# Perceiver block: cross-attention, rotary self-attention and routed expert feed-forward layers

A Trainium2 kernel in raw Bass, and a series of changes to it. Each change is traced through the code, then its result is given.

The sync engine streams weight, key and value units into `raw`, a ring of `RING = 4` slots. For each unit the scalar engine copies a float32r part into `hi`, the vector engine subtracts it into `lo`, and the tensor engine combines hi and lo parts to keep precision. After the two attention stages, each expert item builds a list of up to `CAP = 256` tokens, gathers their rows by indirect DMA on the Pool queue, and transposes them on the tensor engine. Eight gate/up steps alternate between two PSUM banks, `silu`, `h_hi` and `h_lo` carry the hidden values, and the down products go to `Y_BANK`, from which the scalar engine writes scaled rows into `y` for a scatter-add into `out_d`. On the scalar, vector and tensor engines seven items run in a `Fori` loop, the eighth follows it, and further items run in a loop counted at run time; semaphore counts that grow with the item number order the engines.

## The inputs

The reference program's inputs, by name, type and shape:

~~~text
x: float32 [8, 64, 1024]
ctx_2048: float32 [8, 1601, 1024]
mask_BxSx4224_bf0: bool [8, 64, 2112]
L0_xattn_wq: float32 [1024, 1024]
L0_xattn_wk: float32 [1024, 1024]
L0_xattn_wv: float32 [1024, 1024]
L0_xattn_wo: float32 [1024, 1024]
L0_attn_w_qkv: float32 [3072, 1024]
L0_attn_w_out: float32 [1024, 1024]
L0_ffn_Wg: float32 [8, 1024, 1024]
L0_ffn_Wu: float32 [8, 1024, 1024]
L0_ffn_Wd: float32 [8, 1024, 1024]
L0_ffn_Wr: float32 [1024, 8]
L0_ffn_temperature: float32 [1]
~~~

## The kernel

This version passes the check below. Parts that the changes do not touch are left out, as marked.

~~~python
import concourse.bass as bass
from concourse import mybir
from contextlib import ExitStack
F32 = mybir.dt.float32
F32R = mybir.dt.float32r
BF16 = mybir.dt.bfloat16
I32 = mybir.dt.int32
ALU = mybir.AluOpType
ACT = mybir.ActivationFunctionType
AX = mybir.AxisListType
P = 128
B, QL, D, KV = 8, 64, 1024, 1601
C = D // P
TOK = B * QL
TT = TOK // P
H, DH = 16, 64
NE, F = 8, 1024
HALF = 512
UNIT = 2048
RING = 4
AHEAD = RING - 1
KFULL = 3 * HALF
KREM = KV - KFULL
KTAIL = KREM + 1
KEYS = KV + QL
NCH = 14
EPS = 1e-5
U_Q, U_K, U_V = 0, 4, 8
U_KEYS0 = 12
PER_BATCH = 14
U_WO = U_KEYS0 + B * PER_BATCH
U_QKV = U_WO + 4
U_WOUT = U_QKV + 12
U_FFN = U_WOUT + 4
PER_EXPERT = 12
W_FFN = U_FFN - B * PER_BATCH
O_LN1 = 0
O_QK = O_LN1 + 8
O_V = O_QK + 16
O_WO = O_V + 8
O_LN2 = O_WO + 8
O_QKV = O_LN2 + 8
O_WOUT = O_QKV + 24
O_LN3 = O_WOUT + 8
O_FFN = O_LN3 + 8
CAP = 256
NT = CAP // P
ITEMS = 2 * NE
assert NT * P == CAP and 2 * CAP == TOK
ROPE = 3 * DH
LIST = 5
ROUTE = CAP + NE + NE * NE + 3 * TT
SCALE = 1.0 / 32.0
HEAD_SCALE = 0.125
CENTER = 0.36787944117144233
LOWER = 0.21231792754821915
UPPER = 0.5
def released():
    silent, table = 0, []
    def unit(sem, value):
        nonlocal silent
        if sem is None:
            silent += 1
            sem, value = "unit_used", silent
        table.append((sem, value))
    def projection(base, groups):
        for g in range(groups):
            unit(None, 0)
            unit("out_ready", base + 4 * (g + 1))
# ... lines 70 to 89 left out
class Steps:
    def __init__(self, engine, sem):
        self.engine, self.sem, self.n, self.k, self.i, self.per = engine, sem, 0, 0, 0, 0
    def done(self, ins):
        ins.then_inc(self.sem, 1)
        self.k += 1
    def wait(self):
        self.engine.wait_ge(self.sem, self.n + self.k + self.per * self.i)
    def loop(self, i, per):
        self.n, self.k, self.i, self.per = self.n + self.k, 0, i, per
    def end(self, turns):
        assert self.k == self.per, (self.k, self.per)
        self.n, self.k, self.i, self.per = self.n + self.per * turns, 0, 0, 0
def perceiver_block(nc, x_d, ctx_d, keys_d, tail_d, w_d, wr_d, temp_d, ident_d, rope_d, route_d, count_d, out_d):
    with ExitStack() as ctx:
        def sb(name, shape, dt=F32):
            return ctx.enter_context(nc.sbuf_tensor(name, shape, dt))
        def sem(name):
            return ctx.enter_context(nc.semaphore(name))
        new_k_d = nc.dram_tensor("new_keys_t", (P, C, TOK), F32).ap()
        x_mid_d = nc.dram_tensor("x_mid", (P, TT * D), F32).ap()
        new_v_d = nc.dram_tensor("new_values", (TOK, D), F32).ap()
        x_norm_d = nc.dram_tensor("x_norm", (TOK, D), F32).ap()
        ps = ctx.enter_context(nc.psum_tensor("ps", [P, 8, HALF], F32))
# ... lines 114 to 182 left out
        ho_hi = sem("ho_hi")
        ho_split = sem("ho_split")
        wr_hi_done = sem("wr_hi_done")
        wr_split = sem("wr_split")
        logits_ready = sem("logits_ready")
        logits_out = sem("logits_out")
        logits_turned = sem("logits_turned")
        z_ready = sem("z_ready")
        ez_ready = sem("ez_ready")
        dist_ready = sem("dist_ready")
        edist_ready = sem("edist_ready")
        silu_done = sem("silu_done")
        rope_loaded = sem("rope_loaded")
        route_loaded = sem("route_loaded")
        count_loaded = sem("count_loaded")
        member_ready = sem("member_ready")
        rank_ready = sem("rank_ready")
        counts_ready = sem("counts_ready")
        routed = sem("routed")
        x_norm_stored = sem("x_norm_stored")
        sel_built = sem("sel_built")
        list_summed = sem("list_summed")
        list_ready = sem("list_ready")
        target_ready = sem("target_ready")
        gathered = [sem(f"gathered{n}") for n in range(NT)]
# ... lines 208 to 210 left out
        gu_ready = sem("gu_ready")
        h_split = sem("h_split")
        y_ready = sem("y_ready")
        y_done = sem("y_done")
        scattered = sem("scattered")
        pool_passed = sem("pool_passed")
        meta_ready = sem("meta_ready")
        with ExitStack() as phase:
            def pb(name, shape, dt=F32):
                return phase.enter_context(nc.sbuf_tensor(name, shape, dt))
            qs = pb("qs", [P, 2, C, P], F32R)
            pt = pb("pt", [P, NCH, P], F32R)
            S = pb("scores", [P, 2, KEYS])
            lorow = pb("lorow", [QL, 2, HALF])
            olo = pb("olo", [QL, D])
            O = pb("attended", [QL, D])
# ... lines 227 to 230 left out
            wr_raw = pb("wr_raw", [P, C, NE])
            temp = small[:, 14, 31:32]
        with ExitStack() as phase:
            qk = pb("qk", [P, TT, 2 * D])
# ... lines 235 to 237 left out
            heads = pb("heads", [P, 3, H])
            rope_c = pb("rope_c", [P, ROPE])
            cos_t, sin_t, mask_t = (rope_c[:, j * DH:(j + 1) * DH] for j in range(3))
            hmx, hsum, hinv = (heads[:, j, :] for j in range(3))
            rope_a, rope_b = sc[:, 0, :].rearrange("p (s n) -> p s n", s=2), sc[:, 1, :].rearrange("p (s n) -> p s n", s=2)
            xn2 = sc[:, :, :]
        with ExitStack() as phase:
            with ExitStack() as early:
                def eb(name, shape, dt=F32):
                    return early.enter_context(nc.sbuf_tensor(name, shape, dt))
                rows = eb("rows", [P, NT, D])
                y = eb("y", [P, NT, D])
                sel = eb("sel", [P, TT, CAP], BF16)
                token_w = eb("token_w", [P, TT, ITEMS, LIST], BF16)
                item_list = eb("item_list", [P, TT, LIST], BF16)
                listed = eb("listed", [P, NT, LIST])
                slot_token = eb("slot_token", [P, NT])
                slot_w = eb("slot_w", [P, NT])
                source = eb("source", [P, NT], I32)
                target = eb("target", [P, 2, NT], I32)
                target_w = eb("target_w", [P, NT])
            pb("qk_space", [P, TT, 2 * D])
            h_hi = pb("h_hi", [P, C, CAP], F32R)
            h_lo = pb("h_lo", [P, C, CAP], F32R)
            count_c = pb("count_c", [P, 2 * P])
            earlier, ones = count_c[:, 0:P], count_c[:, P:2 * P]
            route_c = pb("route_c", [P, ROUTE])
            places = route_c[:, 0:CAP]
            expert_ids = route_c[:, CAP:CAP + NE]
            earlier_expert = route_c[:, CAP + NE:CAP + NE + NE * NE]
            token_id, token_p, token_t = (route_c[:, CAP + NE + NE * NE + j * TT:CAP + NE + NE * NE + (j + 1) * TT]
                                          for j in range(3))
        logits_t = xq[0:NE, TT * D:TT * D + TOK]
        silu = xq[:, TT * D:TT * D + 2 * CAP].rearrange("p (s n) -> p s n", s=2)
        xg = act_hi
        def xn_rows(n, t):
            if n == 2 and t >= 2:
                return qkt[:, :, :].rearrange("p (s c) n -> p s (c n)", s=2)[:, t - 2, :]
            return (xn1 if n == 0 else xn2)[:, t % 2, :]
        v = x
        free = released()
        release = {"gu_ready": gu_ready, "y_ready": y_ready, "out_ready": out_ready, "unit_used": unit_used,
                   "s_ready": s_ready, "o_ready": o_ready}
        assert len(free) == U_FFN + NE * PER_EXPERT
        block = ctx.enter_context(nc.Block())
        @block.sync
        def _(sp):
            def load(k, src, per=0, i=0, dst=None):
                if k >= RING:
                    sp.wait_ge(lo_done, k - RING + 1 + per * i)
                sp.dma_start(raw[:, k % RING, :] if dst is None else dst, src).then_inc(landed[k % RING], 16)
            def load_keys(k, b, per=0, i=0, first=False):
                for u in range(6):
                    load(k + u, keys_d[b, u], per, i)
# ... lines 292 to 297 left out
            def load_values(k, b, per=0, i=0):
                for u in range(6):
                    load(k + u, ctx_d[b, 2 * P * u:2 * P * (u + 1), :].rearrange("(j p) d -> p j d", p=P), per, i,
                         raw[:, (k + u) % RING, :].rearrange("p (j d) -> p j d", j=2))
                load(k + 6, ctx_d[b, KFULL:KV, :], per, i, raw[0:KREM, (k + 6) % RING, 0:D])
                sp.dma_start(raw[0:QL, (k + 6) % RING, D:2 * D],
                             new_v_d[bass.ds(b * QL, QL), :]).then_inc(new_landed, 16)
# ... lines 305 to 336 left out
        def _(pool):
# ... lines 338 to 361 left out
            pool.dma_start(out_d.rearrange("(t p) d -> p t d", p=P), x[:, :, :]).then_inc(scattered, 16)
            def gather(e):
                pool.wait_ge(list_ready, e + 1)
                pool.sem_inc(pool_passed, 1)
                pool.wait_ge(x_norm_stored, 16 * TT)
                for n in range(NT):
                    pool.indirect_dma_start(rows[:, n, :], None, x_norm_d,
                                            bass.IndirectOffsetOnAxis(ap=source[:, n:n + 1], axis=0))\
                        .then_inc(gathered[n], 16)
            def scatter(e):
                for g in range(2):
                    for n in range(NT):
                        pool.wait_ge(y_done, 4 * e + (2 * g + n + 2))
                        pool.sem_inc(pool_passed, 1)
                        pool.wait_ge(scattered, 16)
                        pool.indirect_dma_start(out_d.rearrange("t (g d) -> (t g) d", g=2),
                                                bass.IndirectOffsetOnAxis(ap=target[:, g, n:n + 1], axis=0),
                                                y[:, n, g * HALF:(g + 1) * HALF], None, compute_op=ALU.add)\
                            .then_inc(scattered, 16)
            gather(0)
            for e in range(NE):
                if e + 1 < NE:
                    gather(e + 1)
                scatter(e)
            pool.wait_ge(scattered, 64 * NE + 16)
            pool.wait_ge(meta_ready, 1)
            more = pool.value_load(meta[0:1, 0:1], min_val=0, max_val=NE)
            with pool.If(more > 0):
                with pool.Fori(0, more) as j:
                    gather(j + NE)
                    scatter(j + NE)
                    pool.wait_ge(scattered, 64 * j + (64 * (NE + 1) + 16))
        TURN_BANK = 2
        LIST_BANK = 5
        Y_BANK = (6, 2)
        LN_BANK = (4, 0, 4)
        KEY_LAST, VALUE_LAST = "keys", "values"
        def part(buf, k, kind):
            if kind == KEY_LAST:
                return buf[:, k % RING, 0:C * (KTAIL + QL)]
            if kind == VALUE_LAST:
                return buf[0:KREM, k % RING, :]
            return buf[:, k % RING, :]
        def kind_of(pos):
            return {6: KEY_LAST, 13: VALUE_LAST}.get(pos % PER_BATCH)
        @block.scalar
        def _(act):
            def split(k, per=0, i=0, kind=None, used=None):
                act.wait_ge(landed[k % RING], 16 * (per // RING) * i + 16 * (k // RING + 1))
                if kind:
                    b2 = (k - U_KEYS0 - 6) // 7
                    act.wait_ge(new_landed, 16 * (b2 + 1) + 16 * (per // 7) * i)
                if used:
                    act.wait_ge(*used)
                elif k >= RING:
                    name, value = free[k - RING + per]
                    grows = free[k - RING + 2 * per][1] - value
                    act.wait_ge(release[name], grows * i + (value - grows) if per else value)
                act.activation(part(hi, k, kind), part(raw, k, kind), ACT.Copy).then_inc(hi_done, 1)
            def norm(n, base, after=lambda t: None):
                for t in range(TT):
                    act.wait_ge(stats_ready, TT * n + t + 1)
                    act.activation(std[:, t:t + 1], mv[:, t, 1:2], ACT.Sqrt, bias=eps[:, 0:1]).then_inc(std_ready, 1)
                for j in range(2 * TT):
                    t, h = j // 2, j % 2
                    act.wait_ge(out_ready, base + j + 1)
                    act.activation(act_hi[:, 4 * h:4 * h + 4, t * P:(t + 1) * P],
                                   ps[:, LN_BANK[n] + j % 4, :].rearrange("p (c n) -> p c n", c=4),
                                   ACT.Copy).then_inc(ln_hi, 1)
                    if h:
                        after(t)
            def first_units(t):
                if t > 0:
                    split(t - 1)
            act.wait_ge(eps_set, 1)
            norm(0, O_LN1, first_units)
            act.wait_ge(router_loaded, 16)
            act.activation(wr_hi[:, :, :], wr_raw[:, :, :], ACT.Copy).then_inc(wr_hi_done, 1)
            for k in range(U_Q, U_KEYS0):
                split(k + AHEAD)
            def q_hi(s, b, i=0):
                if s >= 2:
                    act.wait_ge(s_ready, 4 * (s - 1) + 8 * i)
                act.activation(qs[:, s % 2, :, 0:QL], q[:, b, :, :], ACT.Copy).then_inc(q_hi_done, 1)
            def score_rows(s, j, i=0):
                n = 4 * s + j
                w = HALF if j < 3 else KTAIL + QL
                act.wait_ge(s_ready, n + 1 + 8 * i)
                if n >= 2:
                    act.wait_ge(s_evac, n - 1 + 8 * i)
                act.activation(lorow[:, j % 2, 0:w], ps[QL:P, j, 0:w], ACT.Copy).then_inc(lorow_ready, 1)
            def exps(s, i=0):
                act.wait_ge(negmax_ready, s + 1 + 2 * i)
                act.activation(S[0:QL, s % 2, :], S[0:QL, s % 2, :], ACT.Exp, bias=nb[:, s % 2:s % 2 + 1], scale=SCALE,
                               accum_out=sums[:, s % 2:s % 2 + 1]).then_inc(p_ready, 1)
            def ot_hi(s, b, i=0):
                act.wait_ge(ot_ready, s + 1 + 2 * i)
                act.activation(act_hi[:, :, bass.ds(b * QL, QL)], ps[:, 6, :].rearrange("p (c n) -> p c n", c=C),
                               ACT.Copy).then_inc(ot_hi_done, 1)
            def step(s, i=0, loop=False, nxt=True):
                per = 2 * PER_BATCH if loop else 0
                k0 = U_KEYS0 + 7 + PER_BATCH * s
                for pos in range(0 if nxt else 7, PER_BATCH):
# ... lines 465 to 475 left out
                    if pos == (4 if nxt else 7):
                        if not nxt:
                            ot_hi(s - 1, s - 1)
                        for h, (a, e) in enumerate(((0, 8), (8, NCH))):
                            act.wait_ge(pt_ready, 2 * s + h + 1 + 4 * i)
                            act.activation(pt[:, a:e, 0:QL],
                                           ps[:, 4 + h, 0:(e - a) * QL].rearrange("p (k n) -> p k n", n=QL),
                                           ACT.Copy).then_inc(pt_hi_done, 1)
                    if pos == 10 and nxt:
                        exps(s + 1, i)
                    if pos == 8 and nxt:
                        q_hi(s + 2, 2 * i + (s + 2), i)
                    if pos == 13:
                        act.wait_ge(o_ready, s + 1 + 2 * i)
                        act.activation(olo[:, :], ps[QL:P, 6:8, :].rearrange("p a n -> p (a n)"),
                                       ACT.Copy).then_inc(olo_ready, 1)
                if not nxt:
                    split(k + AHEAD)
# ... lines 494 to 513 left out
            def heads_t(t):
                for w in range(2):
                    act.wait_ge(tq_ready, 2 * t + w + 1)
                    act.activation(qkt[:, C * w:C * (w + 1), :].rearrange("p c n -> p (c n)"),
                                   ps[:, 2 * w:2 * w + 2, :].rearrange("p a n -> p (a n)"),
                                   ACT.Copy).then_inc(tq_evac, 1)
            def heads_exp(t):
                act.wait_ge(hs_shifted, t + 1)
                act.activation(sc[:, t % 2, :], sc[:, t % 2, :], ACT.Exp).then_inc(hs_exp, 1)
            act.activation(small[:, 14, 30:31], eps[:, :], ACT.Exp)
            heads_t(0)
            heads_t(1)
            heads_exp(0)
            for t in range(TT):
                act.wait_ge(hpt_ready, t + 1)
                for a in range(2):
                    for b in range(2):
                        heads_a = pth[b * QL:(b + 1) * QL, :, :].rearrange("p (m a) n -> p m a n", a=2)[:, :, a, :]
                        act.activation(heads_a, ps[a * QL:(a + 1) * QL, 0:2, :].rearrange("p k (j n) -> p (k j) n", n=P)
                                       [:, :, b * QL:(b + 1) * QL], ACT.Copy).then_inc(hpt_evac, 1)
                if t + 1 < TT:
                    heads_exp(t + 1)
                act.wait_ge(ho_ready, t + 1)
                act.activation(act_hi[:, :, t * P:(t + 1) * P].rearrange("p c (b n) -> p b c n", b=2),
                               ps[:, 6:8, :].rearrange("p b (c n) -> p b c n", c=C), ACT.Copy).then_inc(ho_hi, 1)
                if t + 2 < TT:
                    heads_t(t + 2)
            for k in range(U_WOUT, U_FFN):
                split(k + AHEAD)
            norm(2, O_LN3)
            act.activation(small[:, 14, 29:30], eps[:, :], ACT.Exp).then_inc(y_done, 1)
            act.wait_ge(logits_ready, 1)
            act.activation(logits_t, ps[0:NE, 0, 0:TOK], ACT.Copy).then_inc(logits_out, 1)
            act.wait_ge(z_ready, 1)
            act.activation(small[:, 1, :], small[:, 0, :], ACT.Exp, scale=-1.0).then_inc(ez_ready, 1)
            act.wait_ge(dist_ready, 1)
            act.activation(small[:, 5, :], small[:, 4, :], ACT.Exp, scale=-1.0 / 0.1).then_inc(edist_ready, 1)
            act.activation(small[:, 6, :], small[:, 4, :], ACT.Exp, scale=-1.0 / 0.3).then_inc(edist_ready, 1)
            def turned_hi(e):
                for b in range(4):
                    act.wait_ge(rows_turned, 4 * e + (b + 1))
                    act.activation(xg[:, 2 * b:2 * b + 2, 0:CAP],
                                   ps[:, TURN_BANK + b, :].rearrange("p (c n) -> p c n", c=2),
                                   ACT.Copy).then_inc(xg_hi, 1)
            def item(e, u0, first, more):
                if first:
                    for k in range(AHEAD):
                        split(u0 + k, PER_EXPERT, e)
                    turned_hi(e)
                for k in range(PER_EXPERT):
                    if more or k + AHEAD < PER_EXPERT:
                        split(u0 + k + AHEAD, PER_EXPERT, e, used=(gu_ready, 8 * e + 1) if k == 0 else None)
                    if k < 8:
                        act.wait_ge(gu_ready, 8 * e + (k + 1))
                        act.activation(silu[:, k % 2, :], ps[:, k % 2, 0:CAP], ACT.Silu).then_inc(silu_done, 1)
                    if k == 7 and more:
                        turned_hi(e + 1)
                    if k in (9, 11):
                        g = (k - 9) // 2
                        act.wait_ge(target_ready, e + 1)
                        for n in range(NT):
                            act.wait_ge(y_ready, 4 * e + (2 * g + n + 1))
                            act.activation(y[:, n, g * HALF:(g + 1) * HALF], ps[:, Y_BANK[g] + n, :], ACT.Copy,
                                           scale=target_w[:, n:n + 1]).then_inc(y_done, 1)
            turned_hi(0)
            with act.Fori(0, NE - 1) as e:
                item(e, U_FFN, False, True)
            item(NE - 1, U_FFN, False, False)
            act.wait_ge(meta_ready, 1)
            more = act.value_load(meta[0:1, 0:1], min_val=0, max_val=NE)
            with act.If(more > 0):
                with act.Fori(0, more) as j:
                    item(j + NE, U_FFN, True, False)
        @block.vector
        def _(dve):
            steps = Steps(dve, dve_step)
            def split(k, per=0, i=0, kind=None):
                dve.wait_ge(hi_done, k + 1 + per * i)
                dve.tensor_tensor(part(lo, k, kind), part(raw, k, kind), part(hi, k, kind),
                                  ALU.subtract).then_inc(lo_done, 1)
            def norm(n, base, rows, after=lambda t: None):
                def normalise(t):
                    dve.wait_ge(std_ready, TT * n + t + 1)
                    steps.done(dve.reciprocal(rstd[:, t:t + 1], std[:, t:t + 1]))
                    steps.wait()
                    if t >= 2 and n < 2:
                        dve.wait_ge(out_ready, base + 2 * (t - 2) + 2)
                    dve.tensor_scalar(xn_rows(n, t), x[:, t, :], mv[:, t, 0:1], rstd[:, t:t + 1],
                                      ALU.subtract, ALU.mult).then_inc(xn_ready, 1)
                def transposed_lo(t):
                    for h in range(2):
                        j = 2 * t + h
                        to = (slice(None), slice(4 * h, 4 * h + 4), slice(t * P, (t + 1) * P))
                        dve.wait_ge(ln_hi, 2 * TT * n + j + 1)
                        dve.tensor_tensor(act_lo[to], ps[:, LN_BANK[n] + j % 4, :].rearrange("p (c n) -> p c n", c=4),
                                          act_hi[to], ALU.subtract).then_inc(evacuated, 1)
                for t in range(TT):
                    rows(t)
                    for h in range(2):
                        steps.done(dve.bn_stats(stats[:, t, h, :], x[:, t, h * HALF:(h + 1) * HALF]))
                    steps.wait()
                    dve.bn_aggr(mv[:, t, :], stats[:, t, :, :].rearrange("p h n -> p (h n)")).then_inc(stats_ready, 1)
                    if t in (1, 2) or (n == 2 and t == 3):
                        normalise(t - 1)
                if n == 2:
                    normalise(3)
                for t in range(TT):
                    transposed_lo(t)
                    if n < 2 and t < 2:
                        normalise(2 + t)
                    after(t)
            dve.memset(eps[:, :], EPS).then_inc(eps_set, 1)
            def first_units(t):
                if t > 0:
                    split(t - 1)
# ... lines 629 to 654 left out
            def q_lo(s, b, i=0):
                dve.wait_ge(q_hi_done, s + 1 + 2 * i)
                dve.tensor_tensor(qs[:, s % 2, :, QL:P], q[:, b, :, :], qs[:, s % 2, :, 0:QL],
                                  ALU.subtract).then_inc(q_split, 1)
            def score_add(s, j, i=0):
# ... lines 660 to 665 left out
                dve.tensor_tensor(S[0:QL, s % 2, at:at + w], ps[0:QL, j, 0:w], lorow[:, j % 2, 0:w],
                                  ALU.add).then_inc(s_evac, 1)
            def row_max(s, i=0):
                dve.wait_ge(s_evac, 4 * s + 4 + 8 * i)
                steps.done(dve.tensor_reduce(mx[:, s % 2:s % 2 + 1], S[0:QL, s % 2, :], AX.X, ALU.max))
                steps.wait()
                dve.tensor_scalar(nb[:, s % 2:s % 2 + 1], mx[:, s % 2:s % 2 + 1], -SCALE, None,
                                  ALU.mult).then_inc(negmax_ready, 1)
            def ot_lo(s, b, i=0):
                dve.wait_ge(ot_hi_done, s + 1 + 2 * i)
                dve.tensor_tensor(act_lo[:, :, bass.ds(b * QL, QL)], ps[:, 6, :].rearrange("p (c n) -> p c n", c=C),
                                  act_hi[:, :, bass.ds(b * QL, QL)], ALU.subtract).then_inc(ot_split, 1)
            def step(s, i=0, loop=False, nxt=True):
                per = 2 * PER_BATCH if loop else 0
                k0 = U_KEYS0 + 7 + PER_BATCH * s
                for pos in range(0 if nxt else 7, PER_BATCH):
# ... lines 682 to 704 left out
                    if pos == 13:
                        dve.wait_ge(olo_ready, s + 1 + 2 * i)
                        dve.tensor_tensor(O[:, :], ps[0:QL, 6:8, :].rearrange("p a n -> p (a n)"), olo[:, :],
                                          ALU.add).then_inc(o_evac, 1)
                        steps.done(dve.reciprocal(rinv[:, s % 2:s % 2 + 1], sums[:, s % 2:s % 2 + 1]))
                        dve.wait_ge(o_evac, s + 1 + 2 * i)
# ... lines 711 to 732 left out
            def residual(u0, base, first_bank, n, ln_base):
                def add(g, t):
                    dve.wait_ge(out_ready, base + g * TT + t + 1)
                    to = x[:, t, g * HALF:(g + 1) * HALF]
                    dve.tensor_tensor(to, ps[:, (first_bank + 4 * g) % 8 + t, :], to, ALU.add).then_inc(evacuated, 1)
                def rows(t):
                    add(1, t)
                    dve.wait_ge(evacuated, base + TT + t + 1)
# ... lines 741 to 752 left out
            def rope(g, t, i):
# ... lines 754 to 765 left out
                steps.wait()
                dve.tensor_tensor(qk[:, t, bass.ds(i * D + g * HALF, HALF)], a, b, ALU.add).then_inc(evacuated, 1)
            with dve.Fori(0, 2) as i:
                steps.loop(i, 24)
# ... lines 770 to 784 left out
            def heads_scores(t):
                dve.wait_ge(hs_ready, t + 1)
                s3 = sc[:, t % 2, :].rearrange("p (h n) -> p h n", n=DH)
                dve.scalar_tensor_tensor(out=s3, in0=ps[:, 4:6, :].rearrange("p a (c n) -> p (a c) n", n=DH),
                                         scalar=HEAD_SCALE, in1=mask_t.unsqueeze(1).to_broadcast([P, H, DH]),
                                         op0=ALU.mult, op1=ALU.add).then_inc(hs_used, 1)
                dve.wait_ge(hs_used, t + 1)
                steps.done(dve.tensor_reduce(hmx, s3, AX.X, ALU.max))
# ... lines 793 to 804 left out
            def heads_out(t):
                dve.wait_ge(ho_hi, t + 1)
                to = [a[:, :, t * P:(t + 1) * P].rearrange("p c (b n) -> p b c n", b=2) for a in (act_lo, act_hi)]
                dve.tensor_tensor(to[0], ps[:, 6:8, :].rearrange("p b (c n) -> p b c n", c=C), to[1],
                                  ALU.subtract).then_inc(ho_split, 1)
# ... lines 810 to 818 left out
            def sm(j):
                return small[:, j, :]
            def sm3(j):
                return small[:, j, :].rearrange("p (t e) -> p t e", e=NE)
            def dep(ins):
                steps.done(ins)
                steps.wait()
# ... lines 826 to 852 left out
            dep(dve.scalar_tensor_tensor(out=sm(13), in0=sm(11), scalar=2.0, in1=sm(6),
                                         op0=ALU.is_lt, op1=ALU.mult))
            def normalised(j, at):
                dep(dve.tensor_reduce(small[:, 14, at:at + TT], sm3(j), AX.X, ALU.add))
                dep(dve.tensor_scalar(small[:, 14, at:at + TT], small[:, 14, at:at + TT], 1e-8, None, ALU.max))
# ... lines 858 to 871 left out
            def three_parts(items):
                w, rest = item_w[:, :, items], item_slot[:, :, items]
                dep(dve.tensor_copy(token_w[:, :, items, 2], w))
                dep(dve.tensor_tensor(rest, w, token_w[:, :, items, 2], ALU.subtract))
                dep(dve.tensor_copy(token_w[:, :, items, 3], rest))
                dep(dve.tensor_tensor(token_w[:, :, items, 4], rest, token_w[:, :, items, 3], ALU.subtract))
# ... lines 878 to 891 left out
            def build_list(e, of, later=True):
                if later:
                    dve.wait_ge(list_summed, e)
                for t in range(TT):
                    dve.tensor_scalar(sel[:, t, :], places, item_slot[:, t, of], None,
                                      ALU.is_equal).then_inc(sel_built, 1)
                dve.tensor_copy(item_list[:, :, :], token_w[:, :, of, :].rearrange("p t a k -> p t (a k)"))\
                   .then_inc(sel_built, 1)
            def take_list(e, later=True):
                dve.wait_ge(list_summed, e + 1)
                dep(dve.tensor_copy(listed[:, :, :], ps[:, LIST_BANK, 0:NT * 8].rearrange("p (n k) -> p n k", k=8)
                                    [:, :, 0:LIST]))
                if later:
                    dve.wait_ge(rows_turned, 4 * e)
                dve.tensor_tensor(source[:, :], listed[:, :, 0], listed[:, :, 1], ALU.add).then_inc(list_ready, 1)
                steps.done(dve.tensor_tensor(slot_token[:, :], listed[:, :, 0], listed[:, :, 1], ALU.add))
                dep(dve.tensor_tensor(slot_w[:, :], listed[:, :, 3], listed[:, :, 4], ALU.add))
                dep(dve.tensor_tensor(slot_w[:, :], slot_w[:, :], listed[:, :, 2], ALU.add))
            def take_target(e):
                dve.wait_ge(scattered, 64 * e + 16)
                for g in range(2):
                    steps.done(dve.tensor_scalar(target[:, g, :], slot_token[:, :], 2.0, float(g), ALU.mult, ALU.add))
                steps.wait()
                dve.tensor_copy(target_w[:, :], slot_w[:, :]).then_inc(target_ready, 1)
# ... lines 916 to 932 left out
            for src, to in ((sm3(5), item_w), (over, item_slot)):
                for t in range(TT):
                    dep(dve.tensor_tensor(both, one, src[:, t:t + 1, :].to_broadcast([P, NE, NE]), ALU.mult))
                    dep(dve.tensor_reduce(to[:, t, NE:ITEMS], both, AX.X, ALU.add))
                if to is item_w:
                    three_parts(slice(NE, ITEMS))
            dep(dve.tensor_tensor(both, one, expert_ids.unsqueeze(1).to_broadcast([P, NE, NE]), ALU.mult))
            dep(dve.tensor_reduce(small[:, 10, 1:NE + 1], both, AX.X, ALU.add))
            dep(dve.tensor_reduce(small[:, 10, 0:1], has, AX.X, ALU.add))
            dve.tensor_copy(meta[:, :], small[:, 10, 0:NE + 1]).then_inc(meta_ready, 1)
            dve.wait_ge(meta_ready, 1)
            def turned_lo(e):
                for b in range(4):
                    dve.wait_ge(xg_hi, 4 * e + (b + 1))
                    dve.tensor_tensor(xg[:, 2 * b:2 * b + 2, CAP:2 * CAP],
                                      ps[:, TURN_BANK + b, :].rearrange("p (c n) -> p c n", c=2),
                                      xg[:, 2 * b:2 * b + 2, 0:CAP], ALU.subtract).then_inc(xg_done, 1)
            def item(e, u0, first, more):
                if first:
                    for k in range(AHEAD):
                        split(u0 + k, PER_EXPERT, e)
                    build_list(e, bass.ds(e, 1))
                    take_list(e)
                    turned_lo(e)
                take_target(e)
                for k in range(PER_EXPERT):
                    if more or k + AHEAD < PER_EXPERT:
                        split(u0 + k + AHEAD, PER_EXPERT, e)
                    if k < 8:
                        dve.wait_ge(silu_done, 8 * e + (k + 1))
                        steps.done(dve.tensor_tensor(silu[:, k % 2, :], ps[:, k % 2, CAP:2 * CAP],
                                                     silu[:, k % 2, :], ALU.mult))
                        steps.wait()
                        steps.done(dve.tensor_copy(h_hi[:, k, :], silu[:, k % 2, :]))
                        steps.wait()
                        dve.tensor_tensor(h_lo[:, k, :], silu[:, k % 2, :], h_hi[:, k, :],
                                          ALU.subtract).then_inc(h_split, 1)
                    if k == 1 and more:
                        build_list(e + 1, bass.ds(e + 1, 1))
                    if k == 3 and more:
                        take_list(e + 1)
                    if k == 7 and more:
                        turned_lo(e + 1)
            turned_lo(0)
            with dve.Fori(0, NE - 1) as e:
                steps.loop(e, 22)
                item(e, U_FFN, False, True)
                steps.end(NE - 1)
            item(NE - 1, U_FFN, False, False)
            more = dve.value_load(meta[0:1, 0:1], min_val=0, max_val=NE)
            with dve.If(more > 0):
                with dve.Fori(0, more) as j:
                    steps.loop(j, 22)
                    item(j + NE, U_FFN, True, False)
                    steps.end(0)
        @block.tensor
        def _(pe):
            def unit_ready(k, per=0, i=0):
                pe.wait_ge(lo_done, k + 1 + per * i)
            def three(out, a_hi, a_lo, b_hi, b_lo, first, last):
                pe.matmul(out, a_hi, b_hi, start=first, stop=False)
                pe.matmul(out, a_hi, b_lo, start=False, stop=False)
                return pe.matmul(out, a_lo, b_hi, start=False, stop=last)
            def norm(n, base, t):
                if n == 0 and t == 0:
                    pe.wait_ge(ident_loaded, 16)
                pe.wait_ge(xn_ready, TT * n + t + 1)
                for h in range(2):
                    j = 2 * t + h
                    if j >= 4 or n > 0:
                        pe.wait_ge(evacuated, base + j - 3 if j >= 4 else base - TT)
                    for c in range(4):
                        ins = pe.transpose(ps[:, LN_BANK[n] + j % 4, c * P:(c + 1) * P],
                                           xn_rows(n, t)[:, (4 * h + c) * P:(4 * h + c + 1) * P], ident)
                    ins.then_inc(out_ready, 1)
            def stationary_unit(k, out, wait, per=0, i=0):
                unit_ready(k, per, i)
                for j in range(2):
# ... lines 1011 to 1015 left out
                    yield ins
            def projection(u0, base, first_bank=4, per=0, i=0, out_per=0, before=lambda half, t: None):
                for g in range(2):
                    bank = (first_bank + 4 * g) % 8
# ... lines 1020 to 1043 left out
                    def bank_free(j):
                        pe.wait_ge(evacuated, O_QK + 2 * k + j - 3 + 8 * i)
# ... lines 1046 to 1070 left out
            def turned(out, rows, after_wait):
                if after_wait:
                    return pe.matmul(out, rows, ident[0:QL, 0:QL], start=True, stop=True)
                return pe.transpose(out, rows, ident[0:QL, 0:QL])
            def turn_o(s, i=0):
                pe.wait_ge(o_norm, s + 1 + 2 * i)
                for c in range(C):
                    ins = turned(ps[:, 6, c * QL:(c + 1) * QL], O[:, c * P:(c + 1) * P], c == 0)
                ins.then_inc(ot_ready, 1)
            def step(s, i=0, loop=False, nxt=True):
                per = 2 * PER_BATCH if loop else 0
                k0 = U_KEYS0 + 7 + PER_BATCH * s
# ... lines 1083 to 1129 left out
            step(7, nxt=False)
            def before_wo(half, t):
                if half == 0 and t == 0:
                    pe.wait_ge(ot_split, B - 2)
# ... lines 1134 to 1138 left out
            projection(U_WO, O_WO, 0, before=before_wo)
            def before_qkv(half, t):
                pe.wait_ge(evacuated, O_LN2 + 2 * t + half + 1)
                if half == 0 and t < 2:
                    norm(1, O_LN2, t + 2)
# ... lines 1144 to 1217 left out
            def list_item(e):
                pe.wait_ge(sel_built, (TT + 1) * e + (TT + 1))
                for n in range(NT):
                    for t in range(TT):
                        ins = pe.matmul(ps[:, LIST_BANK, 8 * n:8 * n + LIST], sel[:, t, n * P:(n + 1) * P],
                                        item_list[:, t, :], start=(t == 0), stop=(t == TT - 1))
                ins.then_inc(list_summed, 1)
            def turn_rows(e):
                pe.wait_ge(list_ready, e + 1)
                for n in range(NT):
                    pe.wait_ge(gathered[n], 16 * e + 16)
                for b in range(4):
                    for c in range(2):
                        for n in range(NT):
                            ins = pe.transpose(ps[:, TURN_BANK + b, c * CAP + n * P:c * CAP + (n + 1) * P],
                                               rows[:, n, (2 * b + c) * P:(2 * b + c + 1) * P], ident)
                    ins.then_inc(rows_turned, 1)
            def item(e, u0, first, more):
                if first:
                    pe.wait_ge(y_done, 4 * e + 1)
                    list_item(e)
                    turn_rows(e)
                pe.wait_ge(xg_done, 4 * e + 4)
                for f in range(8):
                    k = u0 + f
                    unit_ready(k, PER_EXPERT, e)
                    if f >= 2:
                        pe.wait_ge(h_split, 8 * e + (f - 1))
                    elif f == 0:
                        pe.wait_ge(routed, 1)
                    for j in range(2):
                        for c in range(C):
                            at = slice(j * D + c * P, j * D + (c + 1) * P)
                            ins = three(ps[:, f % 2, j * CAP:(j + 1) * CAP], hi[:, k % RING, at], lo[:, k % RING, at],
                                        xg[:, c, 0:CAP], xg[:, c, CAP:2 * CAP], c == 0, c == C - 1)
                    ins.then_inc(gu_ready, 1)
                    if f == 2 and more:
                        list_item(e + 1)
                if more:
                    pe.wait_ge(y_done, 4 * e + 1)
                    turn_rows(e + 1)
                for g in range(2):
                    for half in range(2):
                        k = u0 + 8 + 2 * g + half
                        if g == 0:
                            pe.wait_ge(h_split, 8 * e + 4 * (half + 1))
                        elif half == 0 and more:
                            pe.wait_ge(xg_done, 4 * e + 8)
                        if half == 0:
                            pe.wait_ge(y_done, 4 * e + 1)
                        unit_ready(k, PER_EXPERT, e)
                        for n in range(NT):
                            for c in range(4):
                                cc = 4 * half + c
                                rows_of = slice(n * P, (n + 1) * P)
                                cols = slice(c * HALF, (c + 1) * HALF)
                                ins = three(ps[:, Y_BANK[g] + n, :], h_hi[:, cc, rows_of], h_lo[:, cc, rows_of],
                                            hi[:, k % RING, cols], lo[:, k % RING, cols], cc == 0, cc == C - 1)
                            if half == 1:
                                ins.then_inc(y_ready, 1)
                        if half == 0:
                            ins.then_inc(unit_used, 1)
            list_item(0)
            turn_rows(0)
            with pe.Fori(0, NE - 1) as e:
                item(e, U_FFN, False, True)
            item(NE - 1, U_FFN, False, False)
            pe.wait_ge(meta_ready, 1)
            more = pe.value_load(meta[0:1, 0:1], min_val=0, max_val=NE)
# ... lines 1287 to 1289 left out
def kernel(**inputs):
# ... lines 1291 to 1294 left out
    def stationary(w):
        return w.reshape(C, P, -1, P).transpose(2, 1, 0, 3).reshape(-1, P, D)
    def pairs(a, b):
        return np.stack([a, b], axis=2).reshape(-1, P, UNIT)
    def moving(w):
        return w.reshape(2, 4, P, -1, HALF).transpose(3, 0, 2, 1, 4).reshape(-1, P, UNIT)
# ... lines 1301 to 1346 left out
    args = [nc.dram_tensor(k, v.shape, F32, kind="ExternalInput").ap() for k, v in arrays.items()]
    out = nc.dram_tensor("out", (TOK, D), F32, kind="ExternalOutput").ap()
# ... lines 1349 to 1352 left out
~~~

## The check

Each version is built for the chip and then run in the instruction-level simulator with its race detector on. The run must end, and the outputs must be finite and agree with the reference within bounds. A version can fail by a data race (a PSUM bank conflict among them), a semaphore race, a deadlock, NaN or inf, wrong values, a read of memory that it has not written, or a refusal by the build. The simulator fills memory that was never written with NaN and refuses most reads of bytes that still belong to an earlier tile.

## Change 1, to the kernel above

~~~diff
--- before.py
+++ after.py
@@ -192,6 +192,8 @@
         dist_ready = sem("dist_ready")
         edist_ready = sem("edist_ready")
         silu_done = sem("silu_done")
+        gu_lo_done = sem("gu_lo_done")
+        gu_summed = sem("gu_summed")
         rope_loaded = sem("rope_loaded")
         route_loaded = sem("route_loaded")
         count_loaded = sem("count_loaded")
@@ -247,6 +249,7 @@
                     return early.enter_context(nc.sbuf_tensor(name, shape, dt))
                 rows = eb("rows", [P, NT, D])
                 y = eb("y", [P, NT, D])
+                gu_space = eb("gu_space", [P, 4, 2, CAP])
                 sel = eb("sel", [P, TT, CAP], BF16)
                 token_w = eb("token_w", [P, TT, ITEMS, LIST], BF16)
                 item_list = eb("item_list", [P, TT, LIST], BF16)
@@ -269,6 +272,8 @@
                                           for j in range(3))
         logits_t = xq[0:NE, TT * D:TT * D + TOK]
         silu = xq[:, TT * D:TT * D + 2 * CAP].rearrange("p (s n) -> p s n", s=2)
+        gu_lo = gu_space[:, 0:2, :, :]
+        gu = gu_space[:, 2:4, :, :]
         xg = act_hi
         def xn_rows(n, t):
             if n == 2 and t >= 2:
@@ -391,9 +396,9 @@
                     gather(j + NE)
                     scatter(j + NE)
                     pool.wait_ge(scattered, 64 * j + (64 * (NE + 1) + 16))
-        TURN_BANK = 2
+        TURN_BANK = 4
         LIST_BANK = 5
-        Y_BANK = (6, 2)
+        Y_BANK = (0, 2)
         LN_BANK = (4, 0, 4)
         KEY_LAST, VALUE_LAST = "keys", "values"
         def part(buf, k, kind):
@@ -565,7 +570,10 @@
                         split(u0 + k + AHEAD, PER_EXPERT, e, used=(gu_ready, 8 * e + 1) if k == 0 else None)
                     if k < 8:
                         act.wait_ge(gu_ready, 8 * e + (k + 1))
-                        act.activation(silu[:, k % 2, :], ps[:, k % 2, 0:CAP], ACT.Silu).then_inc(silu_done, 1)
+                        act.activation(gu_lo[:, k % 2, :, :], ps[:, 2 * (k % 2):2 * (k % 2) + 2, CAP:2 * CAP],
+                                       ACT.Copy).then_inc(gu_lo_done, 1)
+                        act.wait_ge(gu_summed, 8 * e + (k + 1))
+                        act.activation(silu[:, k % 2, :], gu[:, k % 2, 0, :], ACT.Silu).then_inc(silu_done, 1)
                     if k == 7 and more:
                         turned_hi(e + 1)
                     if k in (9, 11):
@@ -954,13 +962,18 @@
                     build_list(e, bass.ds(e, 1))
                     take_list(e)
                     turned_lo(e)
-                take_target(e)
+                if first:
+                    take_target(e)
                 for k in range(PER_EXPERT):
                     if more or k + AHEAD < PER_EXPERT:
                         split(u0 + k + AHEAD, PER_EXPERT, e)
                     if k < 8:
+                        dve.wait_ge(gu_lo_done, 8 * e + (k + 1))
+                        dve.tensor_tensor(gu[:, k % 2, :, :], ps[:, 2 * (k % 2):2 * (k % 2) + 2, 0:CAP],
+                                          gu_lo[:, k % 2, :, :], ALU.add).then_inc(gu_summed, 1)
+                        dve.wait_ge(gu_summed, 8 * e + (k + 1))
                         dve.wait_ge(silu_done, 8 * e + (k + 1))
-                        steps.done(dve.tensor_tensor(silu[:, k % 2, :], ps[:, k % 2, CAP:2 * CAP],
+                        steps.done(dve.tensor_tensor(silu[:, k % 2, :], gu[:, k % 2, 1, :],
                                                      silu[:, k % 2, :], ALU.mult))
                         steps.wait()
                         steps.done(dve.tensor_copy(h_hi[:, k, :], silu[:, k % 2, :]))
@@ -969,6 +982,8 @@
                                           ALU.subtract).then_inc(h_split, 1)
                     if k == 1 and more:
                         build_list(e + 1, bass.ds(e + 1, 1))
+                    if k == 3 and not first:
+                        take_target(e)
                     if k == 3 and more:
                         take_list(e + 1)
                     if k == 7 and more:
@@ -1242,14 +1257,16 @@
                     k = u0 + f
                     unit_ready(k, PER_EXPERT, e)
                     if f >= 2:
-                        pe.wait_ge(h_split, 8 * e + (f - 1))
+                        pe.wait_ge(gu_summed, 8 * e + (f - 1))
                     elif f == 0:
                         pe.wait_ge(routed, 1)
                     for j in range(2):
                         for c in range(C):
                             at = slice(j * D + c * P, j * D + (c + 1) * P)
-                            ins = three(ps[:, f % 2, j * CAP:(j + 1) * CAP], hi[:, k % RING, at], lo[:, k % RING, at],
-                                        xg[:, c, 0:CAP], xg[:, c, CAP:2 * CAP], c == 0, c == C - 1)
+                            bank = 2 * (f % 2) + j
+                            pe.matmul(ps[:, bank, :], hi[:, k % RING, at], xg[:, c, :], start=c == 0, stop=False)
+                            ins = pe.matmul(ps[:, bank, 0:CAP], lo[:, k % RING, at], xg[:, c, 0:CAP],
+                                            start=False, stop=c == C - 1)
                     ins.then_inc(gu_ready, 1)
                     if f == 2 and more:
                         list_item(e + 1)
@@ -1259,6 +1276,8 @@
                 for g in range(2):
                     for half in range(2):
                         k = u0 + 8 + 2 * g + half
+                        if half == 0:
+                            pe.wait_ge(gu_summed, 8 * e + (7 + g))
                         if g == 0:
                             pe.wait_ge(h_split, 8 * e + 4 * (half + 1))
                         elif half == 0 and more:
~~~

Gate and up products take four banks, with one wide and one narrow matmul per chunk and halves summed through `gu_lo` and `gu`; `TURN_BANK`, `Y_BANK` and `take_target` move. Two things are to be checked: whether `slot_token` and `slot_w` keep item `e`'s values until the moved `take_target(e)` reads them, and whether the next item's gate/up matmuls follow the scalar engine's last reads of `Y_BANK`.

With `first` false, `take_target(e)` stands at `k == 3` directly ahead of `take_list(e + 1)`, which rewrites `slot_token` and `slot_w`. The two `target` multiplies are awaited by `steps.wait()`. The `target_w` copy precedes the awaited `listed` copy in the vector FIFO queue, so item `e`'s values are read first. With `first`, `take_target(e)` follows `take_list(e)`. This place holds.

`y_done` starts at 1, and item e's four scaled copies raise it to 4e + 5. Those at `k == 9` read banks 0 and 1. In item e the tensor engine's `y_done` waits ask for no more than `4 * e + 1`, which the starting count and earlier items supply. At `f == 0` of item e + 1 it waits for `xg_done` 4e + 8, given around `k == 7`; for its unit, which the scalar engine splits at `k == 9` ahead of the copies; and for `routed`. No wait covers the bank 0 copy.

The first matmul, with `bank` 0, can therefore write while `ps[:, Y_BANK[g] + n, :]` is read, a collision under the Trainium skill's "PSUM — Partial Sum Buffer". Banks 2 and 3 at `f == 1` are equally open to the `k == 11` copies, but `f == 0` issues first.

Verdict: it fails with a data race.

Result: the version failed with a data race.

~~~text
PsumBankConflict: PSUM bank conflict (core 0): PE WRITE(ps) and the earlier Activation READ(ps) both use PSUM bank 0, partitions 0-31, and nothing orders them: the earlier instruction is Activation instruction #338 and engine PE is only synchronized with Activation instructions through #337. Two engines may not access one 2048-byte PSUM bank within the same 32-partition quadrant at the same time, reads included and whether or not their bytes overlap (here partitions 0-127 on Activation and 0-127 on PE): the bank is one single-ported RAM per partition and the hardware does not arbitrate. On trn2 the NEFF runs to completion and NRT reports TRAINIUM_NC_ERROR_TYPE_PSUM_COLLISION (NRT_EXEC_COMPLETED_WITH_ERR, code 1004), a colliding read can return corrupted data and a colliding Activation or DVE write is mostly dropped; measured for every pairing of a PE write, an Activation read or write and a DVE read or write in one block, clean across quadrants and across banks. Order the two with a semaphore wait, or put them on different banks. (neuron-cc's scheduler fences such pairs, in a pass concourse does not run; Tile serializes the accesses to each PSUM bank.)
[cut]
~~~

## Change 2, to the kernel above

This one passes the check and is taken as given; a later change starts from it.

~~~diff
--- before.py
+++ after.py
@@ -247,6 +247,7 @@
                     return early.enter_context(nc.sbuf_tensor(name, shape, dt))
                 rows = eb("rows", [P, NT, D])
                 y = eb("y", [P, NT, D])
+                gu_space = eb("gu_space", [P, 4, 2, CAP])
                 sel = eb("sel", [P, TT, CAP], BF16)
                 token_w = eb("token_w", [P, TT, ITEMS, LIST], BF16)
                 item_list = eb("item_list", [P, TT, LIST], BF16)
@@ -269,6 +270,8 @@
                                           for j in range(3))
         logits_t = xq[0:NE, TT * D:TT * D + TOK]
         silu = xq[:, TT * D:TT * D + 2 * CAP].rearrange("p (s n) -> p s n", s=2)
+        gu_lo = gu_space[:, 0:2, :, :]
+        gu = gu_space[:, 2:4, :, :]
         xg = act_hi
         def xn_rows(n, t):
             if n == 2 and t >= 2:
~~~

## Change 3, on top of change 2

~~~diff
--- before.py
+++ after.py
@@ -192,6 +192,8 @@
         dist_ready = sem("dist_ready")
         edist_ready = sem("edist_ready")
         silu_done = sem("silu_done")
+        gu_lo_done = sem("gu_lo_done")
+        gu_summed = sem("gu_summed")
         rope_loaded = sem("rope_loaded")
         route_loaded = sem("route_loaded")
         count_loaded = sem("count_loaded")
@@ -374,7 +376,7 @@
             def scatter(e):
                 for g in range(2):
                     for n in range(NT):
-                        pool.wait_ge(y_done, 4 * e + (2 * g + n + 2))
+                        pool.wait_ge(y_done, 4 * e + (2 * g + n + 4))
                         pool.sem_inc(pool_passed, 1)
                         pool.wait_ge(scattered, 16)
                         pool.indirect_dma_start(out_d.rearrange("t (g d) -> (t g) d", g=2),
@@ -394,9 +396,9 @@
                     gather(j + NE)
                     scatter(j + NE)
                     pool.wait_ge(scattered, 64 * j + (64 * (NE + 1) + 16))
-        TURN_BANK = 2
+        TURN_BANK = 4
         LIST_BANK = 5
-        Y_BANK = (6, 2)
+        Y_BANK = (0, 2)
         LN_BANK = (4, 0, 4)
         KEY_LAST, VALUE_LAST = "keys", "values"
         def part(buf, k, kind):
@@ -544,7 +546,7 @@
             for k in range(U_WOUT, U_FFN):
                 split(k + AHEAD)
             norm(2, O_LN3)
-            act.activation(small[:, 14, 29:30], eps[:, :], ACT.Exp).then_inc(y_done, 1)
+            act.activation(small[:, 14, 29:30], eps[:, :], ACT.Exp).then_inc(y_done, 3)
             act.wait_ge(logits_ready, 1)
             act.activation(logits_t, ps[0:NE, 0, 0:TOK], ACT.Copy).then_inc(logits_out, 1)
             act.wait_ge(z_ready, 1)
@@ -568,7 +570,10 @@
                         split(u0 + k + AHEAD, PER_EXPERT, e, used=(gu_ready, 8 * e + 1) if k == 0 else None)
                     if k < 8:
                         act.wait_ge(gu_ready, 8 * e + (k + 1))
-                        act.activation(silu[:, k % 2, :], ps[:, k % 2, 0:CAP], ACT.Silu).then_inc(silu_done, 1)
+                        act.activation(gu_lo[:, k % 2, :, :], ps[:, 2 * (k % 2):2 * (k % 2) + 2, CAP:2 * CAP],
+                                       ACT.Copy).then_inc(gu_lo_done, 1)
+                        act.wait_ge(gu_summed, 8 * e + (k + 1))
+                        act.activation(silu[:, k % 2, :], gu[:, k % 2, 0, :], ACT.Silu).then_inc(silu_done, 1)
                     if k == 7 and more:
                         turned_hi(e + 1)
                     if k in (9, 11):
@@ -957,13 +962,18 @@
                     build_list(e, bass.ds(e, 1))
                     take_list(e)
                     turned_lo(e)
-                take_target(e)
+                if first:
+                    take_target(e)
                 for k in range(PER_EXPERT):
                     if more or k + AHEAD < PER_EXPERT:
                         split(u0 + k + AHEAD, PER_EXPERT, e)
                     if k < 8:
+                        dve.wait_ge(gu_lo_done, 8 * e + (k + 1))
+                        dve.tensor_tensor(gu[:, k % 2, :, :], ps[:, 2 * (k % 2):2 * (k % 2) + 2, 0:CAP],
+                                          gu_lo[:, k % 2, :, :], ALU.add).then_inc(gu_summed, 1)
+                        dve.wait_ge(gu_summed, 8 * e + (k + 1))
                         dve.wait_ge(silu_done, 8 * e + (k + 1))
-                        steps.done(dve.tensor_tensor(silu[:, k % 2, :], ps[:, k % 2, CAP:2 * CAP],
+                        steps.done(dve.tensor_tensor(silu[:, k % 2, :], gu[:, k % 2, 1, :],
                                                      silu[:, k % 2, :], ALU.mult))
                         steps.wait()
                         steps.done(dve.tensor_copy(h_hi[:, k, :], silu[:, k % 2, :]))
@@ -972,6 +982,8 @@
                                           ALU.subtract).then_inc(h_split, 1)
                     if k == 1 and more:
                         build_list(e + 1, bass.ds(e + 1, 1))
+                    if k == 3 and not first:
+                        take_target(e)
                     if k == 3 and more:
                         take_list(e + 1)
                     if k == 7 and more:
@@ -1237,7 +1249,7 @@
                     ins.then_inc(rows_turned, 1)
             def item(e, u0, first, more):
                 if first:
-                    pe.wait_ge(y_done, 4 * e + 1)
+                    pe.wait_ge(y_done, 4 * e + 3)
                     list_item(e)
                     turn_rows(e)
                 pe.wait_ge(xg_done, 4 * e + 4)
@@ -1245,29 +1257,36 @@
                     k = u0 + f
                     unit_ready(k, PER_EXPERT, e)
                     if f >= 2:
-                        pe.wait_ge(h_split, 8 * e + (f - 1))
+                        pe.wait_ge(gu_summed, 8 * e + (f - 1))
                     elif f == 0:
                         pe.wait_ge(routed, 1)
+                        pe.wait_ge(y_done, 4 * e + 1)
+                    else:
+                        pe.wait_ge(y_done, 4 * e + 3)
                     for j in range(2):
                         for c in range(C):
                             at = slice(j * D + c * P, j * D + (c + 1) * P)
-                            ins = three(ps[:, f % 2, j * CAP:(j + 1) * CAP], hi[:, k % RING, at], lo[:, k % RING, at],
-                                        xg[:, c, 0:CAP], xg[:, c, CAP:2 * CAP], c == 0, c == C - 1)
+                            bank = 2 * (f % 2) + j
+                            pe.matmul(ps[:, bank, :], hi[:, k % RING, at], xg[:, c, :], start=c == 0, stop=False)
+                            ins = pe.matmul(ps[:, bank, 0:CAP], lo[:, k % RING, at], xg[:, c, 0:CAP],
+                                            start=False, stop=c == C - 1)
                     ins.then_inc(gu_ready, 1)
                     if f == 2 and more:
                         list_item(e + 1)
                 if more:
-                    pe.wait_ge(y_done, 4 * e + 1)
+                    pe.wait_ge(y_done, 4 * e + 3)
                     turn_rows(e + 1)
                 for g in range(2):
                     for half in range(2):
                         k = u0 + 8 + 2 * g + half
+                        if half == 0:
+                            pe.wait_ge(gu_summed, 8 * e + (7 + g))
                         if g == 0:
                             pe.wait_ge(h_split, 8 * e + 4 * (half + 1))
                         elif half == 0 and more:
                             pe.wait_ge(xg_done, 4 * e + 8)
                         if half == 0:
-                            pe.wait_ge(y_done, 4 * e + 1)
+                            pe.wait_ge(y_done, 4 * e + 3)
                         unit_ready(k, PER_EXPERT, e)
                         for n in range(NT):
                             for c in range(4):
~~~

Gate and up products take four banks and are summed through `gu_lo` and `gu`, `Y_BANK` and `TURN_BANK` move, and `y_done` starts from three. Two things are to be checked: whether the `y_done` waits at `f == 0` and `f == 1` cover the previous item's reads of `Y_BANK`, and whether each `silu` slot is rewritten only after the `h_lo` subtraction has read it.

The `ACT.Exp` after `norm(2, O_LN3)` raises `y_done` to 3, and the four copies of item e − 1 bring it to 4e, 4e + 1, 4e + 2 and 4e + 3. The first two read banks 0 and 1, the last two banks 2 and 3. Gate/up step f writes banks `2 * (f % 2) + j`. At `f == 0` the wait for `4 * e + 1` needs both copies of banks 0 and 1; the `else`, which is `f == 1`, needs all four before banks 2 and 3 are written. From `f == 2` on, `gu_summed` 8e + f − 1 proves that step f − 2 was summed, and that sum had waited for `gu_lo_done`, so both readers are finished.

The scalar engine writes `silu[:, k % 2, :]` behind `act.wait_ge(gu_summed, 8 * e + (k + 1))`, a count raised by the vector engine's sum of step k. That queue is strict FIFO by the Trainium skill's "PSUM — Partial Sum Buffer". The `h_lo` subtraction two steps earlier precedes a whole step, with its `steps.wait()` calls, ahead of that sum. For `k` 0 and 1 the earlier users are steps 6 and 7 of the previous item. Both places hold.

Verdict: it passes the check.

Result: the version passed the check.

## Change 4, on top of change 3

~~~diff
--- before.py
+++ after.py
@@ -1249,7 +1249,7 @@
                     ins.then_inc(rows_turned, 1)
             def item(e, u0, first, more):
                 if first:
-                    pe.wait_ge(y_done, 4 * e + 3)
+                    pe.wait_ge(y_done, 4 * e + 1)
                     list_item(e)
                     turn_rows(e)
                 pe.wait_ge(xg_done, 4 * e + 4)
~~~

The tensor engine's `y_done` wait ahead of `list_item` and `turn_rows` in the `first` branch of `item` drops from `4 * e + 3` to `4 * e + 1`. Two things are to be checked: whether `list_item` and `turn_rows` write only banks that no pending `y` copy reads, and whether the waits at `f == 0` and `f == 1` order the gate/up matmuls after those copies.

`list_item` writes `LIST_BANK`, bank 5, and `turn_rows` writes `TURN_BANK + b` for four values of `b`, banks 4 to 7. The copies of item e − 1 that may be pending read `Y_BANK[g] + n`, banks 0 to 3, so no bank is shared. Banks 4 to 7 were last read by `turned_hi` and `turned_lo` of item e − 1. The tensor engine passed that item's `xg_done` wait, which counts all four subtractions, each behind its own `xg_hi` copy. Inside item e, `turn_rows` waits for `list_ready` e + 1, and the instruction that raises it follows the awaited `listed` copy out of bank 5.

`y_done` starts at 3, so the copies of item e − 1 bring it to 4e through 4e + 3. The `f == 0` matmuls write banks 0 and 1 behind `4 * e + 1`, reached when both copies of those banks are done. The `f == 1` matmuls write banks 2 and 3 behind `4 * e + 3`, reached after all four. These waits stand ahead of the first gate/up write to each pair, so the lowered wait leaves every reader covered.

Verdict: it passes the check.

Result: the version passed the check.

## Change 5, on top of change 3

~~~diff
--- before.py
+++ after.py
@@ -1286,7 +1286,7 @@
                         elif half == 0 and more:
                             pe.wait_ge(xg_done, 4 * e + 8)
                         if half == 0:
-                            pe.wait_ge(y_done, 4 * e + 3)
+                            pe.wait_ge(y_done, 4 * e + 1)
                         unit_ready(k, PER_EXPERT, e)
                         for n in range(NT):
                             for c in range(4):
~~~

The tensor engine's `y_done` wait at `half == 0`, ahead of the matmuls into `Y_BANK`, drops from `4 * e + 3` to `4 * e + 1`. Two things are to be checked: whether the `gu_summed` waits order these matmuls after the last reads of gate/up sums in the same banks, and whether an earlier wait in `item` orders them after all the previous item's `y` copies.

Matmuls with `g` 0 write banks 0 and 1, and those with `g` 1 write banks 2 and 3. Gate/up step 6 was the last to use banks 0 and 1, step 7 the last to use banks 2 and 3. Each step's banks have two readers: the scalar copy into `gu_lo`, which raises `gu_lo_done`, and the vector sum into `gu`, which waits for that count and raises `gu_summed`. The later `Silu` reads `gu` in SBUF. At `half == 0` the wait `pe.wait_ge(gu_summed, 8 * e + (7 + g))` asks for 8e + 7 or 8e + 8, the sums of steps 6 and 7, so both readers of each pair are done.

`y_done` starts at 3 and gains four per item, so all copies of the items before e give 4e + 3. At `f == 1` the same queue has already waited for `4 * e + 3`. By the Trainium skill's "TensorE: Matmul & The Clock Gate", matmuls start and complete in program order, so the `Y_BANK` matmuls follow that wait. The count `4 * e + 1` at `half == 0` asks for less than what already holds, and the previous item's reads stay ordered.

Verdict: it passes the check.

Result: the version passed the check.
